# A change to a kernel

A Trainium2 kernel in Tile. Each change is traced through the code before it is run; then its result is given, and at the end why.

## The inputs

From the reference program:

~~~python
kernel_name = 'mk_xattn_ffn_d2_seqx_r4_85f874'
~~~

The reference program's inputs, by name, type and shape:

~~~text
x: float32 [8, 100, 512]
ctx_512: float32 [8, 361, 128]
L0_xattn_Wq: float32 [512, 512]
L0_xattn_Wkv_expand: float32 [1024, 128]
L0_xattn_Wout: float32 [512, 512]
L0_ffn_Wg: float32 [8, 512]
L0_ffn_W1: float32 [8, 352, 512]
L0_ffn_W2: float32 [8, 352, 512]
L0_ffn_W3: float32 [8, 512, 352]
L1_xattn_Wq: float32 [2048, 512]
L1_xattn_w_kc_q: float32 [16, 128, 384]
L1_xattn_w_kc_kv: float32 [16, 128, 128]
L1_xattn_W_qr: float32 [16, 384, 64]
L1_xattn_W_kr: float32 [16, 128, 64]
L1_xattn_Wo: float32 [512, 2048]
L1_ffn_w_gate_up: float32 [2816, 512]
L1_ffn_w_down: float32 [512, 1408]
~~~

## The kernel

This version passes the check below. Parts that the changes do not touch are left out, as marked.

~~~python
import math
from contextlib import ExitStack
import numpy as np
import concourse.bass as bass
import concourse.tile as tile
from concourse import mybir
from concourse.bass import ds, ts
from concourse.masks import make_identity
from concourse._compat import with_exitstack
F32 = mybir.dt.float32
BF16 = mybir.dt.bfloat16
I32 = mybir.dt.int32
AF = mybir.ActivationFunctionType
ALU = mybir.AluOpType
AX = mybir.AxisListType
P = 128
B, S, D = 8, 100, 512
N = B * S
L, DC = 361, 128
KC = D // P
NT = (N + P - 1) // P
ROWS = [min(P, N - t * P) for t in range(NT)]
HALF = N // 2
NH0, HD0 = 16, 32
NE, HE = 8, 352
CAP = 256
W = D + 4
NR = NT * P
HCH = [(0, 128), (128, 128), (256, 96)]
NH1, R1, CQ = 16, 64, 384
LC, LP = 3, 121
# ... lines 32 to 38 left out
def tile_kernel(
    ctx: ExitStack,
    tc: tile.TileContext,
    x, ctx_n, ctx_t, rope_cos, rope_sin,
    wq0, wkv0, wout0, wg, w1, w2, w3,
    wq1, wkcq, wqr, wkr, wkckv, wo1, wgu, wdn,
    out,
):
    nc = tc.nc
    def open_pool(name, bufs=1, side="left"):
        guard = tc.tile_pool(name=name, bufs=bufs, side=side)
        pool = guard.__enter__()
        return pool, lambda: guard.__exit__(None, None, None)
    psum = ctx.enter_context(tc.tile_pool(name="psum", bufs=8, space=bass.MemoryType.PSUM))
    keep = ctx.enter_context(tc.tile_pool(name="keep", bufs=1))
    small = ctx.enter_context(tc.tile_pool(name="small", bufs=4))
    rows = ctx.enter_context(tc.tile_pool(name="rows", bufs=2))
    def bank(dtype=F32):
        cols = 512 if dtype == F32 else 1024
        return psum.tile([P, cols], dtype, tag="bank", name="bank")
    turn = [0]
    def evacuate(dst, src):
        turn[0] += 1
        if turn[0] % 2:
            nc.vector.tensor_copy(dst, src)
        else:
            nc.scalar.copy(dst, src)
    ident = keep.tile([P, P], F32, tag="ident", name="ident")
    make_identity(nc, ident)
    ident_bf = keep.tile([P, P], BF16, tag="ident_bf", name="ident_bf")
    nc.vector.tensor_copy(ident_bf, ident)
    ln_eps = keep.tile([P, 1], F32, tag="ln_eps", name="ln_eps")
    nc.vector.memset(ln_eps, LN_EPS)
    SB = NE * CAP // P
    x_slot = tc.dram_tile([1 + NE * CAP + 2 * NR, W], F32, name="x_slot")
    x_acc = tc.dram_tile([NR + CAP, D], F32, name="x_acc")
# ... lines 75 to 79 left out
    nc.gpsimd.iota(
        nobody[:, :, 3].rearrange("p (e i) -> p e i", e=NE), pattern=[[0, NE], [P, CAP // P]],
        base=NR, channel_multiplier=1, allow_small_or_imprecise_dtypes=True,
    )
    xs = [keep.tile([P, D], F32, tag=f"x{t}", name=f"x{t}") for t in range(NT)]
    def layernorm(t, xn=None):
        r = ROWS[t]
        stats = small.tile([P, 6], F32, tag="stats", name="stats")
        nc.vector.bn_stats(stats[:r], xs[t][:r])
        mv = small.tile([P, 2], F32, tag="mv", name="mv")
        nc.vector.bn_aggr(mv[:r], stats[:r])
        sd = small.tile([P, 1], F32, tag="sd", name="sd")
        nc.scalar.activation(sd[:r], mv[:r, 1:2], AF.Sqrt, bias=ln_eps[:r])
        rstd = small.tile([P, 1], F32, tag="rstd", name="rstd")
        nc.vector.reciprocal(rstd[:r], sd[:r])
        if xn is None:
            xn = rows.tile([P, D], F32, tag="xn", name="xn")
        nc.vector.tensor_scalar(
            xn[:r], xs[t][:r], mv[:r, 0:1], rstd[:r], ALU.subtract, ALU.mult
        )
        return xn
    def layernorm_transposed(xnT):
        for t, r in enumerate(ROWS):
            xn = layernorm(t)
            pt = bank().rearrange("p (c q) -> p c q", c=KC)
            for c in range(KC):
                nc.tensor.transpose(pt[:, c, :r], xn[:r, ts(c, P)], ident[:r, :r])
            evacuate(xnT[:, :, ds(t * P, r)], pt[:, :, :r])
    def quantise(v, q, scale, tmp, r, n):
        amax = small.tile([P, 1], F32, tag="amax", name="amax")
        nc.vector.tensor_reduce(amax[:r], v, AX.X, ALU.max, apply_absolute_value=True)
        nc.vector.tensor_scalar(scale, amax[:r], 1.0 / QMAX, QEPS, ALU.mult, ALU.max)
        inv = small.tile([P, 1], F32, tag="inv", name="inv")
        nc.vector.reciprocal(inv[:r], scale)
# ... lines 114 to 143 stand in the diff
    nc.sync.dma_start(
        x_acc[NR:, :].rearrange("(n p) d -> p n d", p=P),
        zeros.unsqueeze(1).to_broadcast([P, CAP // P, D]),
    )
    mask = at.tile([S, 4, S], BF16, tag="mask", name="mask")
    nc.gpsimd.memset(mask, 0.0)
    nc.gpsimd.affine_select(
        out=mask, in_=mask, compare_op=ALU.is_ge, fill=NEG, base=0,
# ... lines 152 to 187 stand in the diff
                sc[j][:S, : 4 * S], ident_bf[:S, :S], mask.rearrange("p g k -> p (g k)"),
                start=True, stop=False,
            )
        for g in range(4):
# ... lines 192 to 217 stand in the diff
            for g in range(4):
                nc.tensor.transpose(pt[:S, ts(g, S)], s[:, 4 * j + g, :], ident[:S, :S])
# ... lines 220 to 230 stand in the diff
            oT[:, :, ts(b, S)], po[:, : KC * S].rearrange("p (c q) -> p c q", c=KC)
        )
    QD = D // 4
    def project_part(t, po, lhs, rhs, chunks, c0, c1):
        r = ROWS[t]
        for c in range(c0, c1):
            if r == P:
                nc.tensor.matmul(
                    po[:, :D], lhs[:, c, ds(t * P, r)], rhs[:, c, :],
                    start=(c == 0), stop=(c == chunks - 1),
                )
                continue
            for j in range(4):
                nc.tensor.matmul(
                    po[ds(r * j, r), :QD], lhs[:, c, ds(t * P, r)], rhs[:, c, ts(j, QD)],
                    start=(c == 0), stop=(c == chunks - 1),
                )
    def project_add(t, po):
        r = ROWS[t]
        if r == P:
            nc.vector.tensor_tensor(xs[t], po[:, :D], xs[t], ALU.add)
            return
        for j in range(4):
            cols = xs[t][:r, ts(j, QD)]
            nc.vector.tensor_tensor(cols, po[ds(r * j, r), :QD], cols, ALU.add)
    def project_tile(t, lhs, rhs, chunks):
# ... lines 257 to 265 stand in the diff
        return gp.tile([P, NT], dtype, tag=tag, name=tag)
    rank = gate_tile("rank")
    base = gate_tile("base")
    for e in range(NE):
        nc.gpsimd.memset(rank[:, :, e : e + 1], float(NE - e))
        nc.gpsimd.memset(base[:, :, e : e + 1], float(1 + CAP * e))
    before = gp.tile([P, P], BF16, tag="before", name="before")
    nc.gpsimd.memset(before, 1.0)
    nc.gpsimd.affine_select(
        out=before, in_=before, compare_op=ALU.is_gt, fill=0.0, base=0,
        pattern=[[1, P]], channel_multiplier=-1,
    )
    ones_bf = gp.tile([P, P], BF16, tag="ones_bf", name="ones_bf")
    nc.gpsimd.memset(ones_bf, 1.0)
    spill = gp.tile([P, 2, NT], F32, tag="spill", name="spill")
    nc.gpsimd.iota(
        spill, pattern=[[NR, 2], [P, NT]], base=1 + NE * CAP, channel_multiplier=1,
        allow_small_or_imprecise_dtypes=True,
    )
    x_all = gp.tile([P, NT, W], F32, tag="x_all", name="x_all")
    nc.gpsimd.iota(
        x_all[:, :, D + 3], pattern=[[P, NT]], base=0, channel_multiplier=1,
# ... lines 288 to 300 stand in the diff
    ms, slot1, to_i = (
        [gate_col(f"{n}{k}", d) for k in range(2)]
        for n, d in (("m", F32), ("slot", F32), ("to", I32))
    )
# ... lines 305 to 346 stand in the diff
            nc.vector.tensor_reduce(m[:, g], s[:, g, :], AX.X, ALU.max)
            nc.vector.tensor_tensor(cand[:, g, :], s[:, g, :], over_experts(m), ALU.is_equal)
            nc.vector.tensor_tensor(cand[:, g, :], cand[:, g, :], rank[:, g, :], ALU.mult)
            nc.vector.tensor_reduce(top[:, g], cand[:, g, :], AX.X, ALU.max)
            nc.vector.tensor_tensor(hot[:, g, :], rank[:, g, :], over_experts(top), ALU.is_equal)
            if k == 0:
                nc.vector.scalar_tensor_tensor(
                    rest[:, g, :], hot[:, g, :], -3e38, score[:, g, :], ALU.mult, ALU.add
                )
                s = rest
        for r, c0, c1 in ((P, t0, full), (ROWS[-1], full, t1)):
            if c0 < c1:
                nc.vector.tensor_tensor(
                    both[:r, c0:c1, :], hots[0][:r, c0:c1, :], hots[1][:r, c0:c1, :], ALU.add
                )
        for t in range(max(t0, 1), t1):
# ... lines 363 to 368 stand in the diff
        nc.tensor.matmul(
            pr[:, cols], before, both.rearrange(flat)[:, cols], start=True, stop=False
        )
        nc.tensor.matmul(
            pr[:, cols], ones_bf, earlier.rearrange(flat)[:, cols], start=False, stop=True
        )
        counts = pr[:, cols].rearrange("p (t e) -> p t e", e=NE)
        nc.vector.tensor_tensor(nb[:, g, :], counts, base[:, g, :], ALU.add)
        nc.vector.scalar_tensor_tensor(
            nb[:, g, :], counts, float(CAP), nb[:, g, :], ALU.is_lt, ALU.mult
        )
        for k in range(2):
            nc.vector.tensor_tensor(tmp[:, g, :], hots[k][:, g, :], nb[:, g, :], ALU.mult)
            nc.vector.tensor_reduce(slot1[k][:, g], tmp[:, g, :], AX.X, ALU.add)
            nc.vector.scalar_tensor_tensor(
                unfit[:, g], slot1[k][:, g], 0.0, spill[:, k, g], ALU.is_equal, ALU.mult
            )
            nc.vector.tensor_tensor(to_i[k][:, g], unfit[:, g], slot1[k][:, g], ALU.add)
        p1, p2 = probs
        nc.vector.tensor_tensor(p2[:, g], ms[1][:, g], ms[0][:, g], ALU.subtract)
        nc.scalar.activation(p2[:, g], p2[:, g], AF.Exp)
        nc.vector.tensor_scalar(p1[:, g], p2[:, g], 1.0, None, ALU.add)
        nc.vector.reciprocal(p1[:, g], p1[:, g])
        nc.vector.tensor_tensor(p2[:, g], p2[:, g], p1[:, g], ALU.mult)
        nc.vector.tensor_tensor(x_all[:, g, D], p1[:, g], p2[:, g], ALU.subtract)
        for t in range(t0, t1):
            r = ROWS[t]
            for k in range(2):
                d = nc.gpsimd.indirect_dma_start(
                    out=x_slot,
                    out_offset=bass.IndirectOffsetOnAxis(ap=to_i[k][:r, t : t + 1], axis=0),
                    in_=x_all[:r, t, :], in_offset=None,
                )
                tc.declare_no_dep(
# ... lines 403 to 417 stand in the diff
                pa[:, :R1], kq_h[:, c, :], qr_h[:, c, :],
                start=(c == 0), stop=(c == CQ // P - 1),
# ... lines 420 to 446 stand in the diff
            pn[:, :NE], ones_bf, both[:, t, :], start=(t == 0), stop=(t == NT - 1)
        )
    most = small.tile([P, 1], F32, tag="most", name="most")
# ... lines 450 to 455 stand in the diff
    w1q = qw.tile([P, KC, 2 * NI], BF16, tag="w1q", name="w1q")
    w2q = qw.tile([P, IT, D], BF16, tag="w2q", name="w2q")
    sw = qw.tile([P, OT + KC], F32, tag="sw", name="sw")
    wkr_sb = qw.tile([P, NH1 // 2, DC], F32, tag="wkr", name="wkr_sb")
    cos_sb = qw.tile([LP, LC, DC], F32, tag="cos", name="cos_sb")
    sin_sb = qw.tile([LP, LC, DC], F32, tag="sin", name="sin_sb")
    nc.sync.dma_start(wkr_sb, wkr)
    nc.sync.dma_start(cos_sb, rope_cos)
    nc.sync.dma_start(sin_sb, rope_sin)
    def quantise_gate_up(n):
        w = ffw.tile([P, D], F32, tag="gu", name=f"gu{n}")
        nc.sync.dma_start(w, wgu[ts(n, P), :])
        q = ffw.tile([P, D], BF16, tag="gu_q", name=f"gu_q{n}")
        quantise(w, q, sw[:, n : n + 1], w, P, D)
        pt = bank(BF16)
        for c in range(KC):
            nc.tensor.transpose(pt[:, ts(c, P)], q[:, ts(c, P)], ident_bf)
        nc.scalar.copy(
            w1q[:, :, ts(n, P)], pt[:, :D].rearrange("p (c o) -> p c o", c=KC)
        )
    def transpose_hidden(q, r, dst):
        for i0, cnt in ((0, 8), (8, IT - 8)):
            pt = bank(BF16).rearrange("p (c q) -> p c q", c=8)
            for i in range(cnt):
                nc.tensor.transpose(pt[:, i, :r], q[:r, ts(i0 + i, P)], ident_bf[:r, :r])
            evacuate(dst[:, ds(i0, cnt), :], pt[:, :cnt, :r])
    def quantise_down(n):
        w = ffw.tile([P, NI], F32, tag="dn", name=f"dn{n}", bufs=1)
        nc.sync.dma_start(w, wdn[ts(n, P), :])
# ... lines 485 to 543 stand in the diff
    HC = CAP // P
    def fetch(e):
        got = []
        for i in range(HC):
            xg = ffw.tile([P, W], F32, tag="row", name=f"xg{e}_{i}", bufs=4)
            nc.sync.dma_start(xg, x_slot[ds(1 + e * CAP + i * P, P), :])
            one = ffw.tile([P, 1], F32, tag="one", name=f"one{e}_{i}", bufs=4)
            nc.vector.tensor_scalar(one, xg[:, D + 2 : D + 3], float(NE - e), None, ALU.is_equal)
            gate = ffw.tile([P, 1], F32, tag="gate", name=f"gate{e}_{i}", bufs=4)
            nc.vector.scalar_tensor_tensor(
                gate, xg[:, D : D + 1], one, xg[:, D + 1 : D + 2], ALU.mult, ALU.add
            )
            place = ffw.tile([P, 1], I32, tag="place", name=f"place{e}_{i}", bufs=4)
            nc.vector.tensor_copy(place, xg[:, D + 3 :])
            got.append((xg, gate, place))
        return got
    def columns_of(e, got):
        xgT = ffw.tile([P, KC, CAP], F32, tag="xgT", name=f"xgT{e}")
        for i in range(HC):
            pt = bank().rearrange("p (c q) -> p c q", c=KC)
            for c in range(KC):
                nc.tensor.transpose(pt[:, c, :], got[i][0][:, ts(c, P)], ident)
            evacuate(xgT[:, :, ts(i, P)], pt)
        return xgT
    slots = {0: fetch(0), 1: fetch(1)}
    turned = {0: columns_of(0, slots[0])}
    for e in range(NE):
        w1_e, w2_e, w3_e = experts.pop(e)
        xgT = turned.pop(e)
        hT = ffw.tile([P, 3, CAP], F32, tag="hT", name=f"hT{e}")
        for m, (m0, mr) in enumerate(HCH):
            pw = bank()
            for j, w in enumerate((w1_e, w2_e)):
                for c in range(KC):
                    nc.tensor.matmul(
                        pw[:mr, ts(j, CAP)], w[:, c, ds(m0, mr)], xgT[:, c, :],
# ... lines 580 to 582 left out
            nc.scalar.activation(s[:mr], pw[:mr, :CAP], AF.Silu)
            nc.vector.tensor_tensor(hT[:mr, m, :], s[:mr], pw[:mr, CAP:], ALU.mult)
        if e + 1 < NE:
            turned[e + 1] = columns_of(e + 1, slots[e + 1])
        for i in range(HC):
            xg, gate, place = slots[e][i]
            py = bank()
            for m, (m0, mr) in enumerate(HCH):
                nc.tensor.matmul(
                    py, hT[:mr, m, ts(i, P)], w3_e[:mr, m, :], start=(m == 0), stop=(m == 2)
                )
            y = ffw.tile([P, D], F32, tag="y_e", name=f"y{e}_{i}", bufs=2)
            if i % 2:
                nc.vector.tensor_scalar(y, py, gate, None, ALU.mult)
            else:
                nc.scalar.activation(y, py, AF.Copy, scale=gate)
            d = nc.gpsimd.indirect_dma_start(
                out=x_acc, out_offset=bass.IndirectOffsetOnAxis(ap=place[:, 0:1], axis=0),
                in_=y, in_offset=None, compute_op=ALU.add,
            )
            tc.declare_no_dep(
                d.ins, group=f"expert{e}", reason="a token has one slot at most of an expert"
            )
            tc.add_to_no_dep_group(f"expert{e}", d.ins)
        slots.pop(e)
        if e + 2 < NE:
            slots[e + 2] = fetch(e + 2)
            experts[e + 2] = load_expert(e + 2)
        if heads_left:
            fold_head(heads_left.pop(0))
        for _ in range(3 if e < 6 else 2):
            quantise_gate_up(gate_up_left.pop(0))
        if e < KC:
            quantise_down(e)
    pt = bank()
    nc.tensor.transpose(pt[: OT + KC, :P], sw, ident)
# ... lines 619 to 628 stand in the diff
    a1, close_a1 = open_pool("attn1")
    a1w, close_a1w = open_pool("attn1w", bufs=2)
    xp, close_xp = open_pool("attn1_x", bufs=2, side="right")
    ctxT = a1.tile([P, NH1, N], F32, tag="ctxT", name="ctxT")
    qr = ctxT[:, NH1 // 2 :, :]
    def context_rows(b):
        kv = a1w.tile([LP, LC, DC], F32, tag="kv", name=f"kv{b}", bufs=1)
        for c in range(LC):
            nc.sync.dma_start(kv[:, c, :], ctx_n[b, ds(c * (LP - 1), LP), :])
        rot = a1w.tile([LP, LC, DC], F32, tag="rot", name=f"rot{b}", bufs=1)
        half = DC // 2
        kvr = a1w.tile([LP, LC, DC], F32, tag="kvr", name=f"kvr{b}")
        return kvr, [
            lambda: nc.gpsimd.tensor_tensor(
                rot[:, :, :half], kv[:, :, half:], sin_sb[:, :, :half], ALU.mult
            ),
            lambda: nc.gpsimd.tensor_tensor(
                rot[:, :, half:], kv[:, :, :half], sin_sb[:, :, half:], ALU.mult
            ),
            lambda: nc.gpsimd.tensor_tensor(kvr, kv, cos_sb, ALU.mult),
            lambda: nc.gpsimd.tensor_tensor(kvr, kvr, rot, ALU.add),
        ]
    def context_columns(b, kvr):
        pt = bank()[:, : LC * LP].rearrange("p (c l) -> p c l", c=LC)
        for c in range(LC):
            nc.tensor.transpose(pt[:, c, :], kvr[:, c, :], ident[:LP, :LP])
        kvT = a1w.tile([P, L], F32, tag="kvT", name=f"kvT{b}")
        nc.scalar.copy(kvT[:, :LP], pt[:, 0, :])
        nc.vector.tensor_copy(
            kvT[:, LP:].rearrange("p (c l) -> p c l", c=LC - 1), pt[:, 1:, 1:]
        )
        return kvT
    for t, r in enumerate(ROWS):
        xn = layernorm(t)
        pt = bank().rearrange("p (c q) -> p c q", c=KC)
        for c in range(KC):
            nc.tensor.transpose(pt[:, c, :r], xn[:r, ts(c, P)], ident[:r, :r])
        xT = xp.tile([P, KC, P], F32, tag="xT", name=f"xT2_{t}")
        nc.scalar.copy(xT[:, :, :r], pt[:, :, :r])
        for p0 in range(0, NH1 // 2, 4):
            pq = bank().rearrange("p (i q) -> p i q", i=4)
            for i in range(4):
                for c in range(KC):
                    nc.tensor.matmul(
                        pq[:, i, :r], wqf[:, c, ts(p0 + i, P)], xT[:, c, :r],
                        start=(c == 0), stop=(c == KC - 1),
                    )
            evacuate(qr[:, ds(p0, 4), ds(t * P, r)], pq[:, :, :r])
# ... lines 677 to 682 left out
    wo_p, close_wo = open_pool("wo", bufs=11, side="right")
# ... lines 684 to 691 left out
    BROWS = NH1 * S
    BTILES = [(k, min(P, BROWS - k)) for k in range(0, BROWS, P)]
    VC = 4 * S
    def queries(b):
        qe = a1w.tile([P, 2, HP * S], F32, tag="qe", name=f"qe{b}")
        for half in range(2):
            pe = [bank(), bank()]
            for i in range(4):
                for par in range(2):
                    nc.tensor.matmul(
                        pe[par][:, ts(i, S)], wkr_sb[ds(R1 * par, R1), 4 * half + i, :],
                        qr[ds(R1 * par, R1), 4 * half + i, ts(b, S)], start=True, stop=True,
                    )
            nc.vector.tensor_copy(qe[:, 0, ts(half, VC)], pe[0][:, :VC])
            nc.scalar.copy(qe[:, 1, ts(half, VC)], pe[1][:, :VC])
        return qe.rearrange("p a q -> p (a q)")
    def scores(qe, kvT, k0, r, odd):
        ps = bank()
        nc.tensor.matmul(ps[:r, :L], qe[:, ds(k0, r)], kvT, start=True, stop=True)
        nm = small.tile([P, 1], F32, tag="nm", name="nm")
        nc.vector.tensor_reduce(nm[:r], ps[:r, :L], AX.X, ALU.max, negate=True)
        e = a1w.tile([P, L], F32, tag="e", name="e", bufs=5)
        sm = small.tile([P, 1], F32, tag="sm1", name="sm1")
        nc.scalar.activation(e[:r], ps[:r, :L], AF.Exp, bias=nm[:r], accum_out=sm[:r])
        rs = small.tile([P, 1], F32, tag="rs1", name="rs1")
        nc.vector.reciprocal(rs[:r], sm[:r])
        (nc.vector if odd else nc.gpsimd).tensor_scalar_mul(e[:r], e[:r], rs[:r])
        return e
    def weights_transposed(e, pT, k0, r):
        pt = bank()[:, : LC * P].rearrange("p (c q) -> p c q", c=LC)
        for c in range(LC):
            nc.tensor.transpose(pt[:LP, c, :r], e[:r, ds(c * (LP - 1), LP)], ident[:r, :r])
        evacuate(pT[:, :, ds(k0, r)], pt[:LP, :, :r])
    def values(b, j, kvr, pT):
        pc = bank()
# ... lines 727 to 747 left out
    for b in range(B):
        more = b + 1 < B
        pT = a1w.tile([LP, LC, BROWS], F32, tag="pT", name=f"pT{b}")
# ... lines 751 to 772 left out
    for h in range(NH1):
        o, k = wo_in.pop(h)
        pw = bank()
# ... lines 776 to 786 left out
    def quantised_rows(t):
        r = ROWS[t]
        xn = layernorm(t)
# ... lines 790 to 793 left out
    def columns_of_rows(t, xq):
        r = ROWS[t]
        pt = bank(BF16).rearrange("p (c q) -> p c q", c=8)
# ... lines 797 to 801 left out
    def hidden(t, sx, xqT):
        r = ROWS[t]
        hid = f2w.tile([P, NI], F32, tag="hid", name="hid")
        for c0 in range(0, NI, 512):
            n = min(512, NI - c0)
            pg, pu = bank(), bank()
# ... lines 808 to 850 left out
    for k in range(NT + 2):
        last = order[k - 1] if 1 <= k <= NT else None
        if k < NT:
            po = bank()
# ... lines 855 to 931 left out
~~~

## The check

Each version is built for the chip and then run in the instruction-level simulator with its race detector on. The run must end, and the outputs must be finite and agree with the reference within bounds. A version can fail by a data race, a semaphore race, a deadlock, NaN or inf, wrong values, a read of memory that it has not written, or a refusal by the build. The simulator fills memory that was never written with NaN and refuses most reads of bytes that still belong to an earlier tile. Tile gives a tile its slot at its first write; tiles of one tag take their slots in the order in which the code first writes them, while other ready work may be reordered; a deadlock over slots is found when the kernel is built.

## Change 1, to the kernel above

~~~diff
--- before.py
+++ after.py
@@ -114,30 +114,26 @@
         nc.vector.tensor_scalar(tmp, v, inv[:r], RND, ALU.mult, ALU.add)
         nc.vector.tensor_scalar(q, tmp, RND, None, ALU.subtract)
     fold, close_fold = open_pool("fold", side="right")
-    ew, close_ew = open_pool("ew", bufs=2, side="right")
+    ate, close_ate = open_pool("attn0_early", side="right")
     at, close_at = open_pool("attn0")
     atw, close_atw = open_pool("attn0w", bufs=2)
-    ate, close_ate = open_pool("attn0_early")
     ctx0 = ate.tile([P, B, S], F32, tag="ctx0", name="ctx0")
-    nc.sync.dma_start(ctx0, ctx_t[:, :, 0:S])
     wkv_sb = ate.tile([P, 2 * D], F32, tag="wkv", name="wkv_sb")
-    nc.sync.dma_start(wkv_sb, wkv0)
-    for t, r in enumerate(ROWS):
-        nc.sync.dma_start(xs[t][:r], x[ds(t * P, r), :])
     wq_sb = ate.tile([P, KC, D], F32, tag="wq", name="wq_sb")
+    xnT = ate.tile([P, KC, N], F32, tag="xnT", name="xnT0")
+    wout_sb = at.tile([P, KC, D], F32, tag="wout", name="wout_sb")
+    def load_x(t):
+        nc.sync.dma_start(xs[t][: ROWS[t]], x[ds(t * P, ROWS[t]), :])
+    nc.sync.dma_start(wkv_sb[:, :D], wkv0[:, :D])
+    nc.sync.dma_start(ctx0[:, : B // 2], ctx_t[:, : B // 2, 0:S])
+    load_x(0)
+    load_x(1)
+    nc.sync.dma_start(ctx0[:, B // 2 :], ctx_t[:, B // 2 :, 0:S])
     nc.sync.dma_start(wq_sb, wq0.rearrange("(c p) o -> p c o", p=P))
-    wout_sb = at.tile([P, KC, D], F32, tag="wout", name="wout_sb")
+    for t in range(2, NT):
+        load_x(t)
+    nc.sync.dma_start(wkv_sb[:, D:], wkv0[:, D:])
     nc.sync.dma_start(wout_sb, wout0.rearrange("(c p) o -> p c o", p=P))
-    def load_expert(e):
-        a = ew.tile([P, KC, HE], F32, tag="w1", name=f"w1_{e}")
-        nc.sync.dma_start(a, w1[e].rearrange("(c p) h -> p c h", p=P))
-        b = ew.tile([P, KC, HE], F32, tag="w2", name=f"w2_{e}")
-        nc.sync.dma_start(b, w2[e].rearrange("(c p) h -> p c h", p=P))
-        c = ew.tile([P, 3, D], F32, tag="w3", name=f"w3_{e}")
-        for m, (m0, mr) in enumerate(HCH):
-            nc.sync.dma_start(c[:mr, m, :], w3[e, ds(m0, mr), :])
-        return a, b, c
-    experts = {0: load_expert(0), 1: load_expert(1)}
     slots_in = x_slot[1 : 1 + NE * CAP, :].rearrange("(n p) d -> p n d", p=P)
     nc.sync.dma_start(slots_in[:, :, :D], zeros.unsqueeze(1).to_broadcast([P, SB, D]))
     nc.sync.dma_start(slots_in[:, :, D:], nobody)
@@ -152,36 +148,68 @@
         pattern=[[0, 4], [-1, S]], channel_multiplier=1,
     )
     kT = at.tile([P, KC, N], F32, tag="kT", name="kT")
-    v_sb = at.tile([S, B, D], F32, tag="v", name="v_sb")
-    for o in range(KC):
-        for h in range(2):
+    oT = at.tile([P, KC, N], F32, tag="oT", name="oT")
+    mv0 = at.tile([P, NT, 2], F32, tag="mv0", name="mv0")
+    nc.gpsimd.memset(mv0, 1.0)
+    sd0 = at.tile([P, NT], F32, tag="sd0", name="sd0")
+    rstd0 = at.tile([P, NT], F32, tag="rstd0", name="rstd0")
+    in_order = tc.manual_schedule(
+        engines={mybir.EngineType.PE, mybir.EngineType.DVE, mybir.EngineType.Activation}
+    )
+    in_order.__enter__()
+    def keys(h):
+        for o in range(KC):
             pk = bank()
             nc.tensor.matmul(
                 pk[:, :HALF], wkv_sb[:, ts(o, P)],
                 ctx0[:, ds(h * 4, 4), :], start=True, stop=True,
             )
-            evacuate(kT[:, o, ts(h, HALF)], pk[:, :HALF])
-    for b in range(B):
+            if h == 0 and o % 2:
+                nc.vector.tensor_copy(kT[:, o, ts(h, HALF)], pk[:, :HALF])
+            else:
+                nc.scalar.copy(kT[:, o, ts(h, HALF)], pk[:, :HALF])
+    def token_stats(mvs, sds, rstds, t0, t1):
+        for t in range(t0, t1):
+            r = ROWS[t]
+            stats = small.tile([P, 6], F32, tag="stats", name="stats")
+            nc.vector.bn_stats(stats[:r], xs[t][:r])
+            nc.vector.bn_aggr(mvs[:r, t, :], stats[:r])
+        nc.scalar.activation(sds[:, t0:t1], mvs[:, t0:t1, 1], AF.Sqrt, bias=ln_eps)
+        nc.vector.reciprocal(rstds[:, t0:t1], sds[:, t0:t1])
+    def token_norm(t):
+        r = ROWS[t]
+        xn = ate.tile([P, D], F32, tag="xn0", name=f"xn0_{t}", bufs=NT)
+        nc.vector.tensor_scalar(
+            xn[:r], xs[t][:r], mv0[:r, t, 0:1], rstd0[:r, t : t + 1], ALU.subtract, ALU.mult
+        )
+        return xn
+    def token_columns(t, xn):
+        r = ROWS[t]
+        pt = bank().rearrange("p (c q) -> p c q", c=KC)
+        for c in range(KC):
+            nc.tensor.transpose(pt[:, c, :r], xn[:r, ts(c, P)], ident[:r, :r])
+        nc.scalar.copy(xnT[:, :, ds(t * P, r)], pt[:, :, :r])
+    def queries0(b):
+        pq = bank()
+        for o in range(KC):
+            for c in range(KC):
+                nc.tensor.matmul(
+                    pq[:, ts(o, S)], wq_sb[:, c, ts(o, P)], xnT[:, c, ts(b, S)],
+                    start=(c == 0), stop=(c == KC - 1),
+                )
+        qT = atw.tile([P, KC, S], F32, tag="qT", name=f"qT{b}", bufs=3)
+        nc.scalar.activation(
+            qT, pq[:, : KC * S].rearrange("p (c q) -> p c q", c=KC), AF.Copy,
+            scale=1.0 / math.sqrt(HD0),
+        )
+        return qT
+    def context_values(b):
         pv = bank()
         nc.tensor.matmul(pv[:S], ctx0[:, b, :], wkv_sb[:, D:], start=True, stop=True)
-        evacuate(v_sb[:, b, :], pv[:S])
-    xnT = ate.tile([P, KC, N], F32, tag="xnT", name="xnT0")
-    layernorm_transposed(xnT)
-    qT = at.tile([P, KC, N], F32, tag="qT", name="qT")
-    for h in range(2):
-        for o in range(KC):
-            pq = bank()
-            for c in range(KC):
-                nc.tensor.matmul(
-                    pq[:, :HALF], wq_sb[:, c, ts(o, P)], xnT[:, c, ts(h, HALF)],
-                    start=(c == 0), stop=(c == KC - 1),
-                )
-            nc.scalar.activation(
-                qT[:, o, ts(h, HALF)], pq[:, :HALF], AF.Copy, scale=1.0 / math.sqrt(HD0)
-            )
-    close_ate()
-    oT = at.tile([P, KC, N], F32, tag="oT", name="oT")
-    def attn0_scores(b):
+        v = atw.tile([S, D], F32, tag="v", name=f"v{b}", bufs=3)
+        nc.scalar.copy(v, pv[:S])
+        return v
+    def attn0_scores(b, qT):
         sc = [bank() for _ in range(4)]
         for j in range(4):
             nc.tensor.matmul(
@@ -192,26 +220,29 @@
             for j in range(4):
                 nc.tensor.matmul(
                     sc[j][:S, ts(g, S)],
-                    qT[ds(32 * j, 32), g, ts(b, S)], kT[ds(32 * j, 32), g, ts(b, S)],
+                    qT[ds(32 * j, 32), g, :], kT[ds(32 * j, 32), g, ts(b, S)],
                     start=False, stop=(g == 3),
                 )
-        s = atw.tile([S, NH0, S], F32, tag="s", name="s", bufs=3)
+        s = atw.tile([S, NH0, S], F32, tag="s", name=f"s{b}")
         mx = atw.tile([S, NH0], F32, tag="mx", name="mx")
-        for j in range(4):
-            rows4 = sc[j][:S, : 4 * S].rearrange("p (g k) -> p g k", g=4)
-            nc.vector.tensor_reduce(mx[:, ts(j, 4)], rows4, AX.X, ALU.max)
-            nc.vector.tensor_tensor(
-                s[:, ts(j, 4), :], rows4,
-                mx[:, ts(j, 4)].unsqueeze(2).to_broadcast([S, 4, S]), ALU.subtract,
-            )
-        nc.scalar.activation(s, s, AF.Exp)
         sm = atw.tile([S, NH0], F32, tag="sm", name="sm")
-        nc.vector.tensor_reduce(sm, s, AX.X, ALU.add)
-        rs = atw.tile([S, NH0], F32, tag="rs", name="rs")
-        nc.vector.reciprocal(rs, sm)
-        nc.gpsimd.tensor_tensor(s, s, rs.unsqueeze(2).to_broadcast([S, NH0, S]), ALU.mult)
-        return s
-    def attn0_values(b, s):
+        return sc, s, mx, sm
+    def less_max(sc, s, mx, j):
+        rows4 = sc[j][:S, : 4 * S].rearrange("p (g k) -> p g k", g=4)
+        nc.vector.tensor_reduce(mx[:, ts(j, 4)], rows4, AX.X, ALU.max)
+        nc.vector.tensor_tensor(
+            s[:, ts(j, 4), :], rows4,
+            mx[:, ts(j, 4)].unsqueeze(2).to_broadcast([S, 4, S]), ALU.subtract,
+        )
+    def exponentials(s, half):
+        nc.scalar.activation(s[:, ts(half, 8), :], s[:, ts(half, 8), :], AF.Exp)
+    def shares(s, sm, half):
+        part = s[:, ts(half, 8), :]
+        nc.vector.tensor_reduce(sm[:, ts(half, 8)], part, AX.X, ALU.add)
+        rs = atw.tile([S, 8], F32, tag="rs", name="rs")
+        nc.vector.reciprocal(rs, sm[:, ts(half, 8)])
+        nc.gpsimd.tensor_tensor(part, part, rs.unsqueeze(2).to_broadcast([S, 8, S]), ALU.mult)
+    def weights_columns(s):
         pT = atw.tile([S, NH0, S], F32, tag="pT", name="pT")
         for j in range(4):
             pt = bank()
@@ -220,11 +251,13 @@
             nc.scalar.copy(
                 pT[:, ts(j, 4), :], pt[:S, : 4 * S].rearrange("p (g k) -> p g k", g=4)
             )
+        return pT
+    def attn0_values(b, v, pT):
         po = bank()
         for g in range(4):
             for j in range(4):
                 nc.tensor.matmul(
-                    po[ds(HD0 * j, HD0), ts(g, S)], v_sb[:, b, ts(4 * g + j, HD0)],
+                    po[ds(HD0 * j, HD0), ts(g, S)], v[:, ts(4 * g + j, HD0)],
                     pT[:, 4 * j + g, :], start=True, stop=True,
                 )
         nc.scalar.copy(
@@ -257,9 +290,71 @@
         po = bank()
         project_part(t, po, lhs, rhs, chunks, 0, chunks)
         project_add(t, po)
+    keys(0)
+    token_stats(mv0, sd0, rstd0, 0, 2)
+    xn0 = [token_norm(0), token_norm(1)]
+    keys(1)
+    token_columns(0, xn0[0])
+    qT = {0: queries0(0)}
+    token_columns(1, xn0[1])
+    token_stats(mv0, sd0, rstd0, 2, NT)
+    xn0 += [token_norm(t) for t in range(2, NT)]
+    qT[1] = queries0(1)
+    token_columns(2, xn0[2])
+    columns = 3
+    soft, vals = {}, {}
+    def batch_step(b):
+        nonlocal columns
+        if b < B:
+            soft[b] = attn0_scores(b, qT.pop(b))
+            sc, s, mx, sm = soft[b]
+            less_max(sc, s, mx, 0)
+            less_max(sc, s, mx, 1)
+        if b >= 1:
+            pT = weights_columns(soft.pop(b - 1)[1])
+        if b < B:
+            exponentials(s, 0)
+            less_max(sc, s, mx, 2)
+            shares(s, sm, 0)
+            less_max(sc, s, mx, 3)
+            vals[b] = context_values(b)
+        if b >= 1:
+            attn0_values(b - 1, vals.pop(b - 1), pT)
+        if b + 2 < B:
+            while columns * P < (b + 3) * S:
+                token_columns(columns, xn0[columns])
+                columns += 1
+        if b < B:
+            exponentials(s, 1)
+        if b + 2 < B:
+            qT[b + 2] = queries0(b + 2)
+    def batch_end(b):
+        _, s, _, sm = soft[b]
+        shares(s, sm, 1)
+    for b in range(2):
+        batch_step(b)
+        batch_end(b)
+    for t in range(3):
+        batch_step(t + 2)
+        batch_end(t + 2)
+        project_tile(t, oT, wout_sb, KC)
+    batch_step(5)
+    batch_end(5)
+    close_ate()
+    ew, close_ew = open_pool("ew", bufs=2, side="right")
+    def load_expert(e):
+        a = ew.tile([P, KC, HE], F32, tag="w1", name=f"w1_{e}")
+        nc.sync.dma_start(a, w1[e].rearrange("(c p) h -> p c h", p=P))
+        b = ew.tile([P, KC, HE], F32, tag="w2", name=f"w2_{e}")
+        nc.sync.dma_start(b, w2[e].rearrange("(c p) h -> p c h", p=P))
+        c = ew.tile([P, 3, D], F32, tag="w3", name=f"w3_{e}")
+        for m, (m0, mr) in enumerate(HCH):
+            nc.sync.dma_start(c[:mr, m, :], w3[e, ds(m0, mr), :])
+        return a, b, c
     gp, close_gp = open_pool("gate", side="right")
     wg_sb = gp.tile([P, KC, NE], F32, tag="wg", name="wg_sb")
     nc.sync.dma_start(wg_sb, wg.rearrange("(c p) e -> p c e", p=P))
+    experts = {0: load_expert(0), 1: load_expert(1)}
     def gate_tile(tag, dtype=F32):
         return gp.tile([P, NT, NE], dtype, tag=tag, name=tag)
     def gate_col(tag, dtype=F32):
@@ -288,13 +383,13 @@
         allow_small_or_imprecise_dtypes=True,
     )
     score = gate_tile("score")
-    nc.vector.memset(score, 0.0)
+    nc.gpsimd.memset(score, 0.0)
     mvs = gp.tile([P, NT, 2], F32, tag="mvs", name="mvs")
-    nc.vector.memset(mvs, 1.0)
+    nc.gpsimd.memset(mvs, 1.0)
     both = gate_tile("both", BF16)
-    nc.vector.memset(both, 0.0)
+    nc.gpsimd.memset(both, 0.0)
     earlier = gate_tile("earlier", BF16)
-    nc.vector.memset(earlier, 0.0)
+    nc.gpsimd.memset(earlier, 0.0)
     sd_all, rstd_all = gate_col("sd_all"), gate_col("rstd_all")
     cand, rest, nb, tmp = (gate_tile(n) for n in ("cand", "rest", "nb", "tmp"))
     hots = [gate_tile(f"hot{k}") for k in range(2)]
@@ -305,42 +400,47 @@
     tops = [x_all[:, :, D + 2], gate_col("top1")]
     probs = [gate_col("p0"), x_all[:, :, D + 1]]
     unfit = gate_col("unfit")
-    def route(t0, t1):
-        g = slice(t0, t1)
-        n = t1 - t0
-        def over_experts(a):
-            return a[:, g].unsqueeze(2).to_broadcast([P, n, NE])
+    def gate_rows(t0, t1):
+        token_stats(mvs, sd_all, rstd_all, t0, t1)
         for t in range(t0, t1):
             r = ROWS[t]
-            stats = small.tile([P, 6], F32, tag="stats", name="stats")
-            nc.vector.bn_stats(stats[:r], xs[t][:r])
-            nc.vector.bn_aggr(mvs[:r, t, :], stats[:r])
             nc.sync.dma_start(x_acc[ds(t * P, r), :], xs[t][:r])
-        nc.scalar.activation(sd_all[:, g], mvs[:, g, 1], AF.Sqrt, bias=ln_eps)
-        nc.vector.reciprocal(rstd_all[:, g], sd_all[:, g])
+            nc.vector.tensor_scalar(
+                x_all[:r, t, :D], xs[t][:r], mvs[:r, t, 0:1], rstd_all[:r, t : t + 1],
+                ALU.subtract, ALU.mult,
+            )
+    def gate_scores(t0, t1):
         pg = bank()
+        xT = {}
         for t in range(t0, t1):
             r = ROWS[t]
-            xn = x_all[:r, t, :D]
-            nc.vector.tensor_scalar(
-                xn, xs[t][:r], mvs[:r, t, 0:1], rstd_all[:r, t : t + 1], ALU.subtract, ALU.mult
-            )
             pt = bank().rearrange("p (c q) -> p c q", c=KC)
             for c in range(KC):
-                nc.tensor.transpose(pt[:, c, :r], xn[:, ts(c, P)], ident[:r, :r])
-            xT = gp.tile([P, KC, P], F32, tag="xT", name=f"xT{t}", bufs=2)
-            nc.scalar.copy(xT[:, :, :r], pt[:, :, :r])
-            for c in range(KC):
-                nc.tensor.matmul(
-                    pg[:r, ts(t, NE)], xT[:, c, :r], wg_sb[:, c, :],
-                    start=(c == 0), stop=(c == KC - 1),
-                )
+                nc.tensor.transpose(pt[:, c, :r], x_all[:r, t, ts(c, P)], ident[:r, :r])
+            xT[t] = gp.tile([P, KC, P], F32, tag="xT", name=f"xT{t}", bufs=2)
+            nc.scalar.copy(xT[t][:, :, :r], pt[:, :, :r])
+            if t > t0:
+                gate_products(pg, t - 1, xT[t - 1])
+        gate_products(pg, t1 - 1, xT[t1 - 1])
         full = min(t1, N // P)
         nc.vector.tensor_copy(
             score[:, t0:full, :], pg[:, t0 * NE : full * NE].rearrange("p (t e) -> p t e", e=NE)
         )
         if full < t1:
             nc.vector.tensor_copy(score[: ROWS[full], full, :], pg[: ROWS[full], ts(full, NE)])
+    def gate_products(pg, t, xT):
+        r = ROWS[t]
+        for c in range(KC):
+            nc.tensor.matmul(
+                pg[:r, ts(t, NE)], xT[:, c, :r], wg_sb[:, c, :],
+                start=(c == 0), stop=(c == KC - 1),
+            )
+    def rank_choices(t0, t1):
+        g = slice(t0, t1)
+        n = t1 - t0
+        full = min(t1, N // P)
+        def over_experts(a):
+            return a[:, g].unsqueeze(2).to_broadcast([P, n, NE])
         s = score
         for k in range(2):
             m, top, hot = ms[k], tops[k], hots[k]
@@ -363,6 +463,8 @@
             nc.vector.tensor_tensor(
                 earlier[:, t, :], earlier[:, t - 1, :], both[:, t - 1, :], ALU.add
             )
+    def give_slots(t0, t1):
+        g = slice(t0, t1)
         pr = bank()
         cols = slice(t0 * NE, t1 * NE)
         flat = "p t e -> p (t e)"
@@ -403,15 +505,17 @@
                     d.ins, group="to_slots", reason="every choice has a slot of its own"
                 )
                 tc.add_to_no_dep_group("to_slots", d.ins)
-    fw, close_fw = open_pool("fold_in", bufs=2, side="right")
+    fw, close_fw = open_pool("fold_in", bufs=3, side="right")
     wqf = fold.tile([P, KC, NH1 * R1], F32, tag="wqf", name="wqf")
-    def fold_head(h):
+    def fold_load(h):
         wq_h = fw.tile([P, D], F32, tag="wq_h", name=f"wq_h{h}")
         nc.sync.dma_start(wq_h, wq1[ts(h, P), :])
         kq_h = fw.tile([P, CQ // P, P], F32, tag="kq_h", name=f"kq_h{h}")
         nc.sync.dma_start(kq_h, wkcq[h].rearrange("(c p) k -> p c k", p=P))
         qr_h = fw.tile([P, CQ // P, R1], F32, tag="qr_h", name=f"qr_h{h}")
         nc.sync.dma_start(qr_h, wqr[h].rearrange("(c p) r -> p c r", p=P))
+        return h, wq_h, kq_h, qr_h
+    def fold_first(h, wq_h, kq_h, qr_h):
         pa = bank()
         for c in range(CQ // P):
             nc.tensor.matmul(
@@ -420,27 +524,47 @@
             )
         a_h = fw.tile([P, R1], F32, tag="a_h", name=f"a_h{h}")
         nc.scalar.copy(a_h, pa[:, :R1])
+        return h, wq_h, a_h
+    def fold_second(h, wq_h, a_h):
         pb = bank()
         for c in range(KC):
             nc.tensor.matmul(pb[:, ts(c, R1)], wq_h[:, ts(c, P)], a_h, start=True, stop=True)
         nc.scalar.copy(
             wqf[:, :, ts(h, R1)], pb[:, : KC * R1].rearrange("p (c r) -> p c r", c=KC)
         )
-    waiting, projected, routed = [], 0, 0
+    def fold_head(h):
+        fold_second(*fold_first(*fold_load(h)))
     heads_left = list(range(NH1))
-    for b in range(B + 2):
-        if b < B:
-            waiting.append((b, attn0_scores(b)))
-        for _ in range(2 if 0 < b < B else 0):
-            fold_head(heads_left.pop(0))
-        if b >= 2:
-            attn0_values(*waiting.pop(0))
-            while projected < NT and projected * P + ROWS[projected] <= (b - 1) * S:
-                project_tile(projected, oT, wout_sb, KC)
-                projected += 1
-            if projected in (3, 5, NT) and projected > routed:
-                route(routed, projected)
-                routed = projected
+    loaded = [fold_load(heads_left.pop(0)) for _ in range(3)]
+    def fold_loaded():
+        first = fold_first(*loaded.pop(0))
+        if len(heads_left) > 10:
+            loaded.append(fold_load(heads_left.pop(0)))
+        fold_second(*first)
+    gate_rows(0, 3)
+    batch_step(6)
+    batch_end(6)
+    gate_scores(0, 3)
+    project_tile(3, oT, wout_sb, KC)
+    batch_step(7)
+    batch_end(7)
+    project_tile(4, oT, wout_sb, KC)
+    gate_rows(3, 5)
+    pT = weights_columns(soft.pop(7)[1])
+    gate_scores(3, 5)
+    attn0_values(7, vals.pop(7), pT)
+    rank_choices(0, 5)
+    project_tile(6, oT, wout_sb, KC)
+    give_slots(0, 5)
+    project_tile(5, oT, wout_sb, KC)
+    gate_rows(5, 7)
+    fold_loaded()
+    gate_scores(5, 7)
+    fold_loaded()
+    rank_choices(5, 7)
+    fold_loaded()
+    give_slots(5, 7)
+    fold_loaded()
     pn = bank()
     for t in range(NT):
         nc.tensor.matmul(
@@ -450,6 +574,9 @@
     nc.vector.tensor_reduce(most, pn[:, :NE], AX.X, ALU.max)
     spilt = gp.tile([P, 1], I32, tag="spilt", name="spilt")
     nc.vector.tensor_scalar(spilt, most, float(CAP), None, ALU.is_gt)
+    fold_loaded()
+    fold_loaded()
+    in_order.__exit__(None, None, None)
     close_atw()
     close_at()
     qw, close_qw = open_pool("qw")
@@ -485,59 +612,6 @@
         q = ffw.tile([P, NI], BF16, tag="dn_q", name=f"dn_q{n}", bufs=1)
         quantise(w, q, sw[:, OT + n : OT + n + 1], w, P, NI)
         transpose_hidden(q, P, w2q[:, :, ts(n, P)])
-    spills = nc.values_load(spilt[0:1, 0:1], min_val=0, max_val=1)
-    with tc.If(spills > 0, preferred_fallthrough_block=False):
-        sp, close_sp = open_pool("spill", side="right")
-        wts = sp.tile([P, NT, NE], F32, tag="wts", name="wts")
-        for k in range(2):
-            nc.vector.scalar_tensor_tensor(
-                probs[k], slot1[k], 0.0, probs[k], ALU.is_equal, ALU.mult
-            )
-            nc.vector.tensor_tensor(
-                hots[k], hots[k], probs[k].unsqueeze(2).to_broadcast([P, NT, NE]), ALU.mult
-            )
-        nc.vector.tensor_tensor(wts, hots[0], hots[1], ALU.add)
-        for e in range(NE):
-            c3 = sp.tile([P, 3, D], F32, tag="sp3", name=f"sp3_{e}")
-            for m, (m0, mr) in enumerate(HCH):
-                nc.sync.dma_start(c3[:mr, m, :], w3[e, ds(m0, mr), :])
-            for t, r in enumerate(ROWS):
-                pt = bank().rearrange("p (c q) -> p c q", c=KC)
-                for c in range(KC):
-                    nc.tensor.transpose(
-                        pt[:, c, :r], x_all[:r, t, ts(c, P)], ident[:r, :r]
-                    )
-                xT = sp.tile([P, KC, P], F32, tag="spx", name=f"spx{e}_{t}")
-                nc.scalar.copy(xT[:, :, :r], pt[:, :, :r])
-                hT = sp.tile([P, 3, P], F32, tag="sph", name=f"sph{e}_{t}")
-                for m, (m0, mr) in enumerate(HCH):
-                    pw = bank()
-                    for j, w in enumerate((w1, w2)):
-                        a = sp.tile([P, KC, P], F32, tag=f"sp{j}", name=f"sp{j}_{e}_{t}_{m}")
-                        nc.sync.dma_start(
-                            a[:, :, :mr], w[e, :, ds(m0, mr)].rearrange("(c p) h -> p c h", p=P)
-                        )
-                        for c in range(KC):
-                            nc.tensor.matmul(
-                                pw[:mr, ds(j * P, r)], a[:, c, :mr], xT[:, c, :r],
-                                start=(c == 0), stop=(c == KC - 1),
-                            )
-                    s = sp.tile([P, P], F32, tag="sps", name="sps")
-                    nc.scalar.activation(s[:mr, :r], pw[:mr, :r], AF.Silu)
-                    nc.vector.tensor_tensor(
-                        hT[:mr, m, :r], s[:mr, :r], pw[:mr, ds(P, r)], ALU.mult
-                    )
-                py = bank()
-                for m, (m0, mr) in enumerate(HCH):
-                    nc.tensor.matmul(
-                        py[:r, :D], hT[:mr, m, :r], c3[:mr, m, :], start=(m == 0), stop=(m == 2)
-                    )
-                nc.vector.scalar_tensor_tensor(
-                    xs[t][:r], py[:r, :D], wts[:r, t, e : e + 1], xs[t][:r], ALU.mult, ALU.add
-                )
-        for t, r in enumerate(ROWS):
-            nc.sync.dma_start(x_acc[ds(t * P, r), :], xs[t][:r])
-        close_sp()
     ff, close_ff = open_pool("ffn0")
     ffw, close_ffw = open_pool("ffn0w", bufs=2)
     gate_up_left = list(range(OT))
@@ -619,10 +693,72 @@
     swT = ff.tile([OT + KC, P], F32, tag="swT", name="swT")
     nc.scalar.copy(swT, pt[: OT + KC, :P])
     nc.sync.dma_start(scale_row, swT)
+    while heads_left:
+        fold_head(heads_left.pop(0))
+    close_ffw()
+    close_ff()
+    spills = nc.values_load(spilt[0:1, 0:1], min_val=0, max_val=1)
+    with tc.If(spills > 0, preferred_fallthrough_block=False):
+        sp, close_sp = open_pool("spill", side="right")
+        wts = sp.tile([P, NT, NE], F32, tag="wts", name="wts")
+        for k in range(2):
+            nc.vector.scalar_tensor_tensor(
+                probs[k], slot1[k], 0.0, probs[k], ALU.is_equal, ALU.mult
+            )
+            nc.vector.tensor_tensor(
+                hots[k], hots[k], probs[k].unsqueeze(2).to_broadcast([P, NT, NE]), ALU.mult
+            )
+        nc.vector.tensor_tensor(wts, hots[0], hots[1], ALU.add)
+        for t in range(NT):
+            nc.vector.memset(xs[t], 0.0)
+        for e in range(NE):
+            c3 = sp.tile([P, 3, D], F32, tag="sp3", name=f"sp3_{e}")
+            for m, (m0, mr) in enumerate(HCH):
+                nc.sync.dma_start(c3[:mr, m, :], w3[e, ds(m0, mr), :])
+            for t, r in enumerate(ROWS):
+                pt = bank().rearrange("p (c q) -> p c q", c=KC)
+                for c in range(KC):
+                    nc.tensor.transpose(
+                        pt[:, c, :r], x_all[:r, t, ts(c, P)], ident[:r, :r]
+                    )
+                xT = sp.tile([P, KC, P], F32, tag="spx", name=f"spx{e}_{t}")
+                nc.scalar.copy(xT[:, :, :r], pt[:, :, :r])
+                hT = sp.tile([P, 3, P], F32, tag="sph", name=f"sph{e}_{t}")
+                for m, (m0, mr) in enumerate(HCH):
+                    pw = bank()
+                    for j, w in enumerate((w1, w2)):
+                        a = sp.tile([P, KC, P], F32, tag=f"sp{j}", name=f"sp{j}_{e}_{t}_{m}")
+                        nc.sync.dma_start(
+                            a[:, :, :mr], w[e, :, ds(m0, mr)].rearrange("(c p) h -> p c h", p=P)
+                        )
+                        for c in range(KC):
+                            nc.tensor.matmul(
+                                pw[:mr, ds(j * P, r)], a[:, c, :mr], xT[:, c, :r],
+                                start=(c == 0), stop=(c == KC - 1),
+                            )
+                    s = sp.tile([P, P], F32, tag="sps", name="sps")
+                    nc.scalar.activation(s[:mr, :r], pw[:mr, :r], AF.Silu)
+                    nc.vector.tensor_tensor(
+                        hT[:mr, m, :r], s[:mr, :r], pw[:mr, ds(P, r)], ALU.mult
+                    )
+                py = bank()
+                for m, (m0, mr) in enumerate(HCH):
+                    nc.tensor.matmul(
+                        py[:r, :D], hT[:mr, m, :r], c3[:mr, m, :], start=(m == 0), stop=(m == 2)
+                    )
+                nc.vector.scalar_tensor_tensor(
+                    xs[t][:r], py[:r, :D], wts[:r, t, e : e + 1], xs[t][:r], ALU.mult, ALU.add
+                )
+        row = sp.tile([P, NT], I32, tag="row", name="row")
+        nc.gpsimd.iota(row, pattern=[[P, NT]], base=0, channel_multiplier=1)
+        for t, r in enumerate(ROWS):
+            nc.gpsimd.indirect_dma_start(
+                out=x_acc, out_offset=bass.IndirectOffsetOnAxis(ap=row[:r, t : t + 1], axis=0),
+                in_=xs[t][:r], in_offset=None, compute_op=ALU.add,
+            )
+        close_sp()
     for t, r in enumerate(ROWS):
         nc.sync.dma_start(xs[t][:r], x_acc[ds(t * P, r), :])
-    close_ffw()
-    close_ff()
     close_fw()
     close_gp()
     close_ew()
~~~

### Trace

1. The hunks in order.
 - Pools: `ate` moves to the right stack above `fold`; `ew` opens later; the x, ctx0 and wkv loads are split.
 - Attention setup: `xnT` goes to `ate`, `oT` to `at`; new `mv0`, `sd0`, `rstd0`; `manual_schedule` fixes the traced order on PE, DVE and Activation.
 - `qT` and `v` become per-batch tiles in `atw` (bufs=3); `s` has 2 bufs; softmax is split in halves.
 - The driver runs `batch_step(0..5)`, then `close_ate()`, opens `ew` and `gp`, and later runs `batch_step(6)` and `batch_step(7)`.
 - Four gate memsets move to gpsimd; `route` is split in four.
 - `fold_in` goes to bufs=3, and fold loads are issued ahead.
 - The spill block moves after the experts and accumulates into `x_acc`.

2. Input writes. `keys(0)` reads `wkv_sb[:, :D]` and `ctx0[:, 0:4]`; `keys(1)` reads the second half of ctx0. Each half has its own DMA traced earlier. The values half has `nc.sync.dma_start(wkv_sb[:, D:], wkv0[:, D:])`, also before its reader. All bytes have writers.

3. Are the statistics defined in all 128 rows? The Sqrt reads `mvs[:, t0:t1, 1]`, while tile 6 has 800-768 = 32 rows. `nc.gpsimd.memset(mv0, 1.0)` fills the rest; for the gate, `nc.gpsimd.memset(mvs, 1.0)` does. A cross-engine dependency that Tile tracks.

4. Does each query have its columns? `queries0(0)` needs 100 columns and has 128. `queries0(1)` needs 200 and has 256. In batch 0, `while columns * P < (b + 3) * S` compares 384 with 300, and `queries0(2)` may read up to 300. In batch 1, 384 < 400 adds tile 3. In batch 5 the target is 800: six tiles give 768, so the seventh is added. `qT[7]` is made in batch 5. Values are covered.

5. Is each projection behind its `oT`? Step t+2 finishes values through batch t+1. Tile 0 has 200 columns against 128, tile 2 has 400 against 384, tile 3 has 600 against 512, tile 4 has 700 against 640. Tiles 6 and 5 follow `attn0_values(7, ...)`. The order holds.

6. PSUM under a fixed order. A middle step b=3 takes four banks in `attn0_scores`, four in `weights_columns`, then `pv`. The four `pt` banks are emptied by ACT copies traced before `exponentials(s, 0)`, so `pv` can get a slot. `less_max(sc, s, mx, 3)` follows `shares`, which needs only ACT and earlier DVE work. `project_add` directly follows its matmuls. No bank cycle appears.

7. `atw` slots. `s(b)` needs `s(b-2)` released; its last read, `weights_columns`, was traced in step b-1. With three bufs, `qT[b+2]` replaces `qT[b-1]`, already read. `v(b)` replaces `v(b-3)`, read in step b-2. These close.

8. Who uses `ate` after its close? `queries0` and `token_columns` are finished by batch 5. But `batch_step(6)` still runs
 `vals[b] = context_values(b)`,
 whose matmul is `nc.tensor.matmul(pv[:S], ctx0[:, b, :], wkv_sb[:, D:], ...)`. Both `ctx0` and `wkv_sb` are `ate` tiles. The same happens for b=7. So two reads of closed-pool tiles are traced after `close_ate()`, `ew`, `gp` and the new tiles' writes.

9. Which tiles land on that space? `ate` per partition: ctx0 3200, wkv 4096, wq 8192, xnT 12800, xn0 7*2048 = 14336; total 42624 bytes. `ew` is 2*(5632+5632+6144) = 34816. The remaining 7808 bytes of the former `ate` go to `gp`, whose `x_all` alone is 14448 bytes. Thus both `ew` and `gp` reuse `ate` space.

10. What do the new tiles wait for? A release depends on every accessor of the old tile, so the release of `ctx0` and `wkv_sb` comes after `context_values(7)`. `ew` tiles are only filled by DMA, and no ordered instruction before batch 7 consumes them; an `ew` wait alone closes no cycle.

11. `gp` is different. `gate_rows(0, 3)` is traced before `batch_step(6)` and writes `sd_all` on ACT and `x_all` on DVE. `gate_scores(0, 3)` writes `xT` (two slots, 4096 bytes, among the last `gp` tags) on ACT before `batch_step(7)`. If any of these waits for `ctx0` or `wkv_sb`, ACT or DVE stands in front of batch 7. `context_values(7)` on PE follows `attn0_scores(7)` and `weights_columns(soft.pop(6)[1])`. PE cannot even pass `gate_products`, which reads `xT`. That is a ring: xT write, release of wkv_sb, matmul of batch 7, PE behind gate_products, xT write.

12. Does the overlap reach those two tiles? `ate` is a right-side pool. If tags are placed upward from the pool's low address, `ctx0` and `wkv_sb` hold its lowest 7296 bytes, exactly the part beyond `ew` that `gp`'s top takes, where late tags such as `xT` sit. A wait on the whole closed pool forms the ring in either layout. The Trainium skill does not say which layout applies.

13. Remaining places. Fold heads: 3 loaded, then loads at 13, 12 and 11 left, six `fold_loaded` calls; ten remain, eight in the expert loop and two in the `while`. A load of head 3 waits for `fold_second(0)`, which does not need it. Pool closing on the right, `fw`, `gp`, `ew`, stays last-in first-out. The spill block clears `xs`, then adds to `x_acc`, before `xs` is reloaded.

14. Weighing. The one serious place is the read of `ctx0` and `wkv_sb` after `close_ate()`, in batches 6 and 7, while gate tiles reuse the space and three engines are held in traced order. The expected outcome is a slot deadlock at build. A pass remains possible if only `xn0` bytes lie under `gp` and late accessors merely delay the expert loads.

Verdict before the run: it deadlocks (chance of passing: 30 in 100).

### Result

The version deadlocked.

~~~text
DeadlockException: Deadlock detected!
Tile wq_h3_1459 (needed by I-1460, InstDMACopy from kernel.py::512) is waiting for a slot of tag 'wq_h' of pool 'fold_in' (bufs=3); all of that tag's slots are held by wq_h0_1004, wq_h1_1010, wq_h2_1016.
Tile kq_h3_1461 (needed by I-1462, InstDMACopy from kernel.py::514) is waiting for a slot of tag 'kq_h' of pool 'fold_in' (bufs=3); all of that tag's slots are held by kq_h0_1006, kq_h1_1012, kq_h2_1018.
Tile qr_h3_1463 (needed by I-1464, InstDMACopy from kernel.py::516) is waiting for a slot of tag 'qr_h' of pool 'fold_in' (bufs=3); all of that tag's slots are held by qr_h0_1008, qr_h1_1014, qr_h2_1020.
Tile bank_1104 (needed by I-1105, InstMatmult from kernel.py::208) is waiting for a slot of tag 'bank' (without tag= or offset=, a tile's tag is its name) of pool 'psum' (bufs=8); all of that tag's slots are held by bank_1039, bank_1040, bank_1041, bank_1042, bank_1071, bank_1077, bank_1083, bank_1089.
If the tiles on a line above must be live at the same time, raise bufs= for their tag or give some of them another tag.
  line 1064, in kernel: with tile.TileContext(nc) as tc:
~~~

## Trying a fix

Steps 8, 10 and 11 found it. bank_1104 is batch 6's pv: score banks 1039–1042 and transpose banks 1071, 1077, 1083, 1089 stay full behind `gate_rows(0, 3)`, whose gp tiles await ctx0 and wkv. The head-3 fold loads queue downstream. Values 6 and 7 must precede `close_ate()`.

~~~diff
--- before.py
+++ after.py
@@ -318,5 +318,6 @@
             shares(s, sm, 0)
             less_max(sc, s, mx, 3)
-            vals[b] = context_values(b)
+            if b < 6:
+                vals[b] = context_values(b)
         if b >= 1:
             attn0_values(b - 1, vals.pop(b - 1), pT)
@@ -341,4 +342,6 @@
     batch_step(5)
     batch_end(5)
+    for b in (6, 7):
+        vals[b] = context_values(b)
     close_ate()
     ew, close_ew = open_pool("ew", bufs=2, side="right")
~~~

All ate readers now precede its close. The three v slots suffice: v6 replaces v3, read in step 4, and v7 replaces v4, read in step 5, leaving v5 live. No space is added. The head-3 loads need only `fold_second(0)`, which does not wait for them. Untested fixed order in the gate and fold phases, and the moved spill block, remain the main risk; a pass is likely. Chance of passing: 86 in 100.

The patched version passed the check.

The pass confirms that the ring is gone; which bytes of `gp` met which `ate` tile stays unshown, and the patched version was not run on a chip. The patch cures the fault by moving two reads. It gives up placing them inside batches 6 and 7.

"must precede `close_ate()`" is too strong: tracing the gate work of `gate_rows(0, 3)` and `gate_scores(0, 3)` after `context_values(7)` would also break this ring, with the two reads still behind the close; that order was not run. "The head-3 loads need only `fold_second(0)`" is inexact: `kq_h` and `qr_h` wait for `fold_first(0)`.

## Why change 1 failed

The deciding rule is Tile's rule for reused space: by default a pool on the bytes of a released pool waits for all of that pool's users, even one traced after the pool's close. In the reported ring, at batch 6, `manual_schedule` turns that wait into a ring, because DVE and ACT may not pass the waiting gate work to empty the banks that PE needs.

Before the change, the setup loop over b made all eight batches' values ahead of `close_ate()`, and `v_sb` in `at` kept them. No read of `ctx0` or `wkv_sb` was left for later.

On a chip. The build stops while the instructions are being ordered, so no program exists and nothing reaches a chip.

The trace in hindsight. The forecast was right. Step 8 decided it, with step 9's sizes, which recount correctly (42624, 34816, 7808, 14448).

Step 6, "No bank cycle appears", is false for batch 6: its `pv` bank is in the reported ring. Its claim that `shares` "needs only ACT and earlier DVE work" is also incomplete: `rs` has two slots, and each is released by a gpsimd multiply. Step 1 says that `xnT` goes to `ate` and `oT` to `at`; both were in those pools before, and only their lines moved up.

Step 11 placed the ring too late: "PE cannot even pass `gate_products`". PE stopped earlier, at the matmul of `context_values(6)`, before any `gate_scores`. The writes in front were those of `gate_rows(0, 3)` or the gpsimd fills it depends on, not `xT`.

Step 12, "exactly the part beyond `ew`", is false: 7296 bytes against 7808. Its layout was a guess; the runs show that a wait formed, but not which tile's bytes it was for.

To carry over. When a pool is closed under a fixed engine order, list every later read of its tiles, including those inside helper functions called afterwards, and check whether writes to the reused space stand in front of those reads, or in front of work on another engine that those reads wait for.
